# Token-major down projection with double-buffered output banks in the feed-forward phase, and a reordered prologue that moves work between engines

A Trainium2 kernel in raw Bass, reviewed for correctness before it was run.

## The reference

~~~python
import numpy as np
import jax
import jax.numpy as jnp
def _softmax(x, axis=-1):
    return jax.nn.softmax(x, axis=axis)
def _gelu(x):
    return jax.nn.gelu(x, approximate=True)
def _silu(x):
    return jax.nn.silu(x)
def _sigmoid(x):
    return jax.nn.sigmoid(x)
def _layernorm(x, axis=-1, eps=1e-05):
    m = jnp.mean(x, axis=axis, keepdims=True)
    v = jnp.var(x, axis=axis, keepdims=True)
    return (x - m) / jnp.sqrt(v + eps)
def _scatter_add(tgt, idx, src, axis=0):
    return tgt.at[idx].add(src)
def _segment_sum(src, seg, n):
    return jax.ops.segment_sum(src, seg, n)
kernel_name = 'mk_seq_postln_d1_jaxref_r8_d91f28'
def setup_inputs(seed: int=0):
    np.random.seed(seed)
    _w = jnp.asarray
    def _L0_attn_setup():
        import jax, jax.numpy as jnp
        import numpy as np
        HIDDEN = 256
        HEADS = 16
        HEAD_DIM = HIDDEN // HEADS
        NEG = -10000000000.0
        key = jax.random.key(seed)
        k1, k2, k3 = jax.random.split(key, 3)
        x = jax.random.normal(k1, (2, 256, HIDDEN), dtype=jnp.float32)
        w_qkv = jax.random.normal(k2, (HIDDEN, 3 * HIDDEN), dtype=jnp.float32) / np.sqrt(HIDDEN)
        w_out = jax.random.normal(k3, (HIDDEN, HIDDEN), dtype=jnp.float32) / np.sqrt(HIDDEN)
        return {'x': x, 'w_qkv': w_qkv, 'w_out': w_out}
    _L0_attn_in = _L0_attn_setup()
    def _L0_ffn_setup():
        import jax, jax.numpy as jnp
        import numpy as np
        E = 16
        D = 256
        H = 176
        HS = 2 * 176
        TOP_K = 6
        ROUTE_SCALE = 1.0
        key = jax.random.key(seed)
        ks = jax.random.split(key, 16)
        s = 0.02
        return {'x': jax.random.normal(ks[0], (4, 128, D), dtype=jnp.float32), 'gate_w': jax.random.normal(ks[1], (E, D), dtype=jnp.float32) * s, 'gate_b': jax.random.normal(ks[2], (E,), dtype=jnp.float32) * s, 'w1': jax.random.normal(ks[3], (E, H, D), dtype=jnp.float32) * s, 'b1': jax.random.normal(ks[4], (E, H), dtype=jnp.float32) * s, 'w2': jax.random.normal(ks[5], (E, D, H), dtype=jnp.float32) * s, 'b2': jax.random.normal(ks[6], (E, D), dtype=jnp.float32) * s, 'w3': jax.random.normal(ks[7], (E, H, D), dtype=jnp.float32) * s, 'b3': jax.random.normal(ks[8], (E, H), dtype=jnp.float32) * s, 'ws1': jax.random.normal(ks[9], (HS, D), dtype=jnp.float32) * s, 'bs1': jax.random.normal(ks[10], (HS,), dtype=jnp.float32) * s, 'ws2': jax.random.normal(ks[11], (D, HS), dtype=jnp.float32) * s, 'bs2': jax.random.normal(ks[12], (D,), dtype=jnp.float32) * s, 'ws3': jax.random.normal(ks[13], (HS, D), dtype=jnp.float32) * s, 'bs3': jax.random.normal(ks[14], (HS,), dtype=jnp.float32) * s}
    _L0_ffn_in = _L0_ffn_setup()
    _d = {'L0_attn_x': _L0_attn_in['x'], 'L0_attn_w_qkv': _L0_attn_in['w_qkv'], 'L0_attn_w_out': _L0_attn_in['w_out'], 'L0_ffn_gate_w': _L0_ffn_in['gate_w'], 'L0_ffn_gate_b': _L0_ffn_in['gate_b'], 'L0_ffn_w1': _L0_ffn_in['w1'], 'L0_ffn_b1': _L0_ffn_in['b1'], 'L0_ffn_w2': _L0_ffn_in['w2'], 'L0_ffn_b2': _L0_ffn_in['b2'], 'L0_ffn_w3': _L0_ffn_in['w3'], 'L0_ffn_b3': _L0_ffn_in['b3'], 'L0_ffn_ws1': _L0_ffn_in['ws1'], 'L0_ffn_bs1': _L0_ffn_in['bs1'], 'L0_ffn_ws2': _L0_ffn_in['ws2'], 'L0_ffn_bs2': _L0_ffn_in['bs2'], 'L0_ffn_ws3': _L0_ffn_in['ws3'], 'L0_ffn_bs3': _L0_ffn_in['bs3']}
    _x0 = _d['L0_attn_x']
    _d['L0_attn_x'] = jax.random.normal(jax.random.fold_in(jax.random.key(seed), 1), (8, 512, 256), dtype=_x0.dtype)
    del _x0
    return _d
def reference(L0_attn_x, L0_attn_w_qkv, L0_attn_w_out, L0_ffn_gate_w, L0_ffn_gate_b, L0_ffn_w1, L0_ffn_b1, L0_ffn_w2, L0_ffn_b2, L0_ffn_w3, L0_ffn_b3, L0_ffn_ws1, L0_ffn_bs1, L0_ffn_ws2, L0_ffn_bs2, L0_ffn_ws3, L0_ffn_bs3):
    def _L0_attn_ref(x, w_qkv, w_out):
        import jax, jax.numpy as jnp
        import numpy as np
        HIDDEN = 256
        HEADS = 16
        HEAD_DIM = HIDDEN // HEADS
        NEG = -10000000000.0
        b, s, _ = x.shape
        qkv = x @ w_qkv
        qkv = qkv.reshape(b, s, 3, HEADS, HEAD_DIM)
        q, k, v = (qkv[:, :, 0], qkv[:, :, 1], qkv[:, :, 2])
        scale = jnp.sqrt(jnp.float32(HEAD_DIM)).astype(x.dtype)
        q = q / scale
        scores = jnp.einsum('bqhd,bkhd->bhqk', q, k)
        causal_mask = jnp.arange(s)[:, None] >= jnp.arange(s)[None, :]
        scores = jnp.where(causal_mask[None, None], scores, NEG)
        attn = jax.nn.softmax(scores, axis=-1)
        out = jnp.einsum('bhqk,bkhd->bqhd', attn, v).reshape(b, s, HIDDEN)
        return out @ w_out
    def _L0_ffn_ref(x, gate_w, gate_b, w1, b1, w2, b2, w3, b3, ws1, bs1, ws2, bs2, ws3, bs3):
        import jax, jax.numpy as jnp
        import numpy as np
        E = 16
        D = 256
        H = 176
        HS = 2 * 176
        TOP_K = 6
        ROUTE_SCALE = 1.0
        shape = x.shape
        xf = x.reshape(-1, shape[-1])
        scores = xf @ gate_w.T
        probs = jax.nn.softmax(scores.astype(jnp.float32), axis=-1)
        biased = probs + gate_b
        _, idx = jax.lax.top_k(biased, TOP_K)
        weights = jnp.take_along_axis(probs, idx, axis=1) * ROUTE_SCALE
        weights = weights.astype(x.dtype)
        onehot = jax.nn.one_hot(idx, E, dtype=weights.dtype)
        cw = jnp.einsum('tk,tke->te', weights, onehot)
        def expert_step(y, params):
            W1, B1, W2, B2, W3, B3, c = params
            h = jax.nn.silu(xf @ W1.T + B1) * (xf @ W3.T + B3)
            out = h @ W2.T + B2
            return (y + c[:, None] * out, None)
        y0 = jnp.zeros_like(xf)
        y, _ = jax.lax.scan(expert_step, y0, (w1, b1, w2, b2, w3, b3, cw.T))
        z = jax.nn.silu(xf @ ws1.T + bs1) * (xf @ ws3.T + bs3) @ ws2.T + bs2
        return (y + z).reshape(shape)
    x = L0_attn_x
    x = _layernorm(x + _L0_attn_ref(x, L0_attn_w_qkv, L0_attn_w_out), axis=-1)
    x = _layernorm(x + _L0_ffn_ref(x, L0_ffn_gate_w, L0_ffn_gate_b, L0_ffn_w1, L0_ffn_b1, L0_ffn_w2, L0_ffn_b2, L0_ffn_w3, L0_ffn_b3, L0_ffn_ws1, L0_ffn_bs1, L0_ffn_ws2, L0_ffn_bs2, L0_ffn_ws3, L0_ffn_bs3), axis=-1)
    return x
_drawn_inputs = setup_inputs
def setup_inputs(seed=0):
    import zlib
    import numpy as np
    out = dict(_drawn_inputs(seed))
    spreads = {}
    factors = {'L0_ffn_gate_w': 8.0,
     'L0_ffn_gate_b': 8.0,
     'L0_ffn_w1': 8.0,
     'L0_ffn_b1': 8.0,
     'L0_ffn_w2': 8.0,
     'L0_ffn_b2': 26.424,
     'L0_ffn_w3': 8.0,
     'L0_ffn_b3': 8.0,
     'L0_ffn_ws1': 2.863,
     'L0_ffn_bs1': 23.304,
     'L0_ffn_ws2': 2.816,
     'L0_ffn_bs2': 14.499,
     'L0_ffn_ws3': 2.832,
     'L0_ffn_bs3': 25.831}
    for name, (base, spread) in spreads.items():
        noise = np.random.default_rng([zlib.crc32(name.encode()), seed]).standard_normal(out[name].shape)
        drawn = base * np.exp(spread * noise) if base else spread * noise
        out[name] = jnp.asarray(drawn.astype(out[name].dtype))
    for name, factor in factors.items():
        out[name] = (out[name] * factor).astype(out[name].dtype)
    return out
~~~

## The kernel before

This version passed the check below.

Parts that the change does not touch are left out, as marked.

~~~python
from contextlib import ExitStack
import numpy as np
import concourse.bass as bass
from concourse import mybir
P = 128
B, S, D = 8, 512, 256
HEADS, HD = 16, 16
E, H, HS, TOP_K = 16, 176, 352, 6
KD = D // P
QT = S // P
GH = 4
NG = HEADS // GH
SUBS = 8
STACK = 6 * HD
SHIFT_ROWS = 3
Q_BLOCKS = (0, 0, 0, 1, 1, 2)
K_BLOCKS = (0, 1, 2, 0, 1, 0)
FILLS = 11
HT = -(-(E * H + HS) // P)
HT_ROUTED = E * H // P
EPS = 1e-5
MASKED = -1e30
TAKEN = -3.0e38
TWO_ONES = float(np.array([0x3F803F80], np.uint32).view(np.float32)[0])
ABOVE_ALL = 3.3e38
PROB_FILLS = [(kt, (2 * pair + i,)) for kt in (0, 1) for pair in range(2) for i in range(2)] + [
    (kt, (2 * pair, 2 * pair + 1)) for kt in (2, 3) for pair in range(2)]
PROB_FILLS_OF_SUB = [(0, 1), (2, 3), (4, 5), (6, 7), (8,), (9,), (10,), (11,)]
SF = len(PROB_FILLS)
ST_BANKS = 3
assert SF % ST_BANKS == 0
SCORE_FILLS = (
    [(3, (h,)) for h in range(4)] + [(2, (h,)) for h in range(4)] + [(1, (0, 1)), (1, (2, 3)), (0, (0, 1, 2, 3))]
)
FILLS_OF_SUB = [(0, 1), (2,), (3, 4), (5,), (6, 7), (8,), (9,), (10,)]
MISC = {
# ... lines 37 to 41 left out
REST_AT = {(0, 1): 0, (0, 3): 1, (0, 5): 2, (0, 7): 3}
PARTS_AT = {(0, 2): 0, (0, 4): 1, (0, 6): 2, (1, 0): 3}
SUM_AT = {(1, 5): 0, (1, 7): 1}
STATS_AT = {(1, 6): 0, (2, 0): 1}
NORMALIZE_AT = {(2, 2): 0, (2, 3): 1}
ROUTE_AT = {(3, 1): 0, (3, 2): 1, (3, 3): 2, (3, 4): 3, (3, 5): 4}
ATTEND_AT = {0: 1, 1: 2, 2: 3}
SHIFT_AT = {(g, s): s - 2 for g in range(NG) for s in (2, 3)}
SPLIT_X_AT = (3, 4)
SOFTMAX_AT = (3, 2)
INVERSE_AT = (2, 1)
READ_AT, ROWS_AT, RECIP_AT, NORM_AT, ATTEND_FIRST_AT = 3, 4, 5, 6, 7
NEXT_BATCH = ("q0", "q1", "k0", "k1", "v0", "v1")
QK = NEXT_BATCH[:4]
BATCH_BEFORE = ("t0", "t1", "p0", "p1", "x0", "x1", "r", "c")
PROLOGUE = ["q0", "q1", "k0", "k1", "v0", "v1", "m"]
EPILOGUE = list(BATCH_BEFORE)
ROWS_TILE = 1
FIRST_W_AT = {(3, 4): 0, (3, 5): 1}
EPILOGUE_AT = {2: "t0", 3: "t1", 4: "p0", 5: "p1", 7: "x0", 8: "x1", 9: "r", 11: "c"}
INVERSE_TILE, NORMALIZE_TILE, SOFTMAX_TILE, STORE_X1_TILE, STORE_C_TILE = 5, 6, 10, 11, 12
W_AFTER_A = 16
# ... lines 64 to 70 left out
MISC_FIRST = [k for k in MISC if has(0, k[0], MISC[k])]
# ... lines 72 to 80 left out
FILLS_BEFORE_EPILOGUE = (
# ... lines 82 to 86 left out
def postln_layer(nc, xT, x, wqk, wv, wo, gw, gb, wt, b13, b2, out):
    fp32, f32r, bf16 = mybir.dt.float32, mybir.dt.float32r, mybir.dt.bfloat16
    ALU, ACT, AX = mybir.AluOpType, mybir.ActivationFunctionType, mybir.AxisListType
    ctx = ExitStack()
    phase_a = ExitStack()
    def sem(name):
        return ctx.enter_context(nc.semaphore(name))
    def sb(name, shape, dt=fp32, where=ctx):
        return where.enter_context(nc.sbuf_tensor(name, shape, dt))
    def sa(name, shape, dt=fp32):
        return sb(name, shape, dt, phase_a)
    with ctx:
        x1_d = nc.dram_tensor("x1_d", (B, P, QT, D), fp32).ap()
        x1T_d = nc.dram_tensor("x1T_d", (B, 2, P, KD, S), fp32).ap()
        c_d = nc.dram_tensor("c_d", (3, E, B, S), fp32).ap()
# ... lines 102 to 113 left out
        XT = [sa(f"xT_{n}", [P, KD, S], f32r) for n in ("hi", "lo")]
        WQK = [sa(f"wqk_{n}", [P, KD, 4, P], f32r) for n in ("hi", "lo")]
        WV = [sa(f"wv_{n}", [P, KD, D], f32r) for n in ("hi", "lo")]
# ... lines 117 to 129 left out
        WO = [sa(f"wo_{n}", [P, KD, D], f32r) for n in ("hi", "lo")]
        GW = sa("gw_hi_lo", [P, KD, 2 * E], f32r)
# ... lines 132 to 156 left out
        CT = [sb(f"cT_{n}", [2 * E + 1, S], f32r) for n in range(2)]
        bias = sb("bias13", [P, 2, HT])
        B2 = [sb(f"b2_{n}", [2 * E + 1, D], f32r) for n in ("hi", "lo")]
        c_all = [sb(f"c_all{n}", [P, S]) for n in range(2)]
        gated = [sb(f"gated{n}", [P, S]) for n in range(2)]
        hidden = [sb(f"hidden{n}", [P, S]) for n in range(2)]
        b2_raw = hidden[1][0:2 * E + 1, 0:D]
        h_hi = [sb(f"h_hi{n}", [P, S], f32r) for n in range(2)]
        h_lo = [sb(f"h_lo{n}", [P, S], f32r) for n in range(2)]
        w_all = sb("w_hi_lo", [P, HT, 2, 6, P], f32r)
        W = [w_all[:, :, n] for n in range(2)]
        X1T.append(sb("x1T_1", [P, 2, KD, S], f32r))
        y_T = sb("y_T", [P, KD, S])
        x1_b = sb("x1_b", [P, QT, D])
        psum = ctx.enter_context(nc.psum_tensor("psum", [P, 8, S], fp32))
        st = [psum[:, n, :] for n in range(ST_BANKS)]
        sm = [psum[:, 4 + n, :] for n in range(2)]
        ov = psum[:, 6, :]
        shared = [psum[:, n, :] for n in (3, 7)]
        shared_late = [psum[:, n, :] for n in (6, 7)]
        PROLOGUE_BANKS = [psum[:, n, :] for n in (0, 1, 2, 3, 6, 7)]
        u_ps = [psum[:, n, :] for n in range(2)]
        v_ps = [psum[:, 2 + n, :] for n in range(2)]
        y_ps = [psum[:, 4 + n, :] for n in range(2)]
        tr_ps = [psum[:, 6 + n, :] for n in range(2)]
        w_loaded = sem("w_loaded")
        gw_loaded = sem("gw_loaded")
        xT_loaded = sem("xT_loaded")
        xres_loaded = sem("xres_loaded")
        cleared = sem("cleared")
        ones_set = sem("ones_set")
        consts = sem("consts")
        w_hi_done = sem("w_hi_done")
        w_lo_done = sem("w_lo_done")
        xT_hi_done = sem("xT_hi_done")
# ... lines 192 to 233 left out
        gated_done = sem("gated_done")
        v_used = sem("v_used")
        hidden_done = sem("hidden_done")
        h_hi_done = sem("h_hi_done")
        h_lo_done = sem("h_lo_done")
        down_done = sem("down_done")
        y_T_done = sem("y_T_done")
        tr_full = sem("tr_full")
        y_sum = sem("y_sum")
        ln2_step = sem("ln2_step")
        rstd2_step = sem("rstd2_step")
        y_done = sem("y_done")
        out_stored = sem("out_stored")
        block = ctx.enter_context(nc.Block())
        PARTS3 = ((0, 0), (0, 1), (1, 0))
        LAST = B - 1
        STEPS_R = 10
        def settle(eng, passed):
            eng.sem_inc(passed, 1)
        def by_two(eng, body, first, second_last):
            with eng.Fori(0, (second_last - first + 1) // 2) as turn:
                for k in range(2):
                    body(2 * turn + (first + k), (first + k) % 2)
        @block.sync
        def _(sp):
            sp.dma_start(xT_raw[:], xT[0]).then_inc(xT_loaded, 16)
            sp.dma_start(wqk_raw, wqk).then_inc(w_loaded, 16)
            sp.dma_start(wv_raw, wv).then_inc(w_loaded, 16)
            sp.dma_start(wo_raw, wo).then_inc(w_loaded, 16)
            sp.dma_start(gw_raw[:], gw).then_inc(gw_loaded, 16)
            sp.dma_start(gate_b[:], gb).then_inc(gw_loaded, 16)
            def load_stack(nb, par):
                for n, (dst, blocks) in enumerate(((stack_q[par], Q_BLOCKS), (stack_k[par], K_BLOCKS))):
                    sp.wait_ge(part_l_done, 4 * nb + (2 * n + 2))
                    for j, part in enumerate(blocks):
                        sp.dma_start(dst[HD * j:HD * j + HD, :, :], parts[n][part][:]).then_inc(stack_loaded, 16)
            def load_shift(G, par, gpar, g):
                sp.wait_ge(shift_step, 4 * G + 4)
# ... lines 272 to 275 left out
            def iteration(b, par):
                last = isinstance(b, int) and b == LAST
                first = isinstance(b, int) and b == 0
                if not last:
                    sp.wait_ge(xT_lo_done, b + 2)
                    sp.dma_start(xT_raw[:], xT[b + 2]).then_inc(xT_loaded, 16)
                load_shift(4 * b + 1, par, 1, 1)
                if not last:
# ... lines 284 to 316 left out
            def load_chunk(c, par):
                sp.dma_start(X1T[par][:].bitcast(fp32), x1T_d[c].rearrange("n p k t -> p n k t")).then_inc(
                    x1T_loaded[par], 16)
                sp.dma_start(CT[par][0:E, :].bitcast(fp32), c_d[1, :, c, :]).then_inc(x1T_loaded[par], 16)
                sp.dma_start(CT[par][E:2 * E, :].bitcast(fp32), c_d[2, :, c, :]).then_inc(x1T_loaded[par], 16)
            def load_c_all(T, c, t, tpar):
                if not (isinstance(T, int) and T < 2):
                    sp.wait_ge(hidden_done, T - 1)
# ... lines 325 to 327 left out
                for e, lo, hi in ((first_e, 0, edge), (last_e, edge, P)):
                    sp.dma_start(c_all[tpar][lo:hi, :], c_d[0, e, c, :].partition_broadcast(hi - lo)).then_inc(
                        c_all_loaded[tpar], 16)
            def chunk(c, par):
                whole = isinstance(c, int)
                for t in range(HT_ROUTED):
                    if whole and c == 0 and t + 2 < HT:
                        load_w(t + 2)
                    load_c_all(HT * c + t, c, t, (par + t) % 2)
                    if whole and c == 0 and t == STORE_X1_TILE:
                        store_x1(LAST)
                    if whole and c == 0 and t == STORE_C_TILE:
                        store_c(LAST)
                    if t == 4 and not (whole and c == LAST):
                        if not (whole and c == 0):
                            sp.wait_ge(y_T_done, 2 * c)
                        load_chunk(c + 1, 1 - par)
                    if t == 9:
                        if not (whole and c == 0):
                            sp.wait_ge(y_done, c)
                            store_out(c - 1)
                            sp.wait_ge(out_stored, 16 * c)
                        sp.dma_start(x1_b[:], x1_d[c]).then_inc(x1b_loaded, 16)
                for t in range(HT_ROUTED, HT - 2):
                    if whole and c == 0:
                        load_w(t + 2)
            def store_out(c):
                sp.dma_start(out[c], x1_b[:]).then_inc(out_stored, 16)
            def load_first_chunk():
                sp.wait_ge(part_l_done, 4 * B)
                sp.wait_ge(stack_loaded, 192 * B)
                sp.wait_ge(xT_lo_done, B + 1)
                sp.wait_ge(st_full, SF * NG * LAST + 1)
                load_w(0)
# ... lines 362 to 366 left out
            for n, (dst, blocks) in enumerate(((stack_q[0], Q_BLOCKS), (stack_k[0], K_BLOCKS))):
                for bank in range(2):
                    sp.wait_ge(misc_free[bank], n + 1)
                for part, ready in enumerate((None, part_m_done, part_l_done)):
                    if ready:
                        sp.wait_ge(ready, 2 * n + 2)
                    for j in range(6):
                        if blocks[j] == part:
                            sp.dma_start(dst[HD * j:HD * j + HD, :, :], parts[n][part][:]).then_inc(
                                stack_loaded, 16)
            sp.wait_ge(xT_lo_done, 1)
            sp.dma_start(xT_raw[:], xT[1]).then_inc(xT_loaded, 16)
            load_shift(0, 0, 0, 0)
            iteration(0, 0)
# ... lines 381 to 391 left out
        def _(pe):
# ... lines 393 to 431 left out
            def attend(G, par, g, kt):
# ... lines 433 to 439 left out
                last.then_inc(pv_done, 1)
            def project_qk(misc, full, nb, tile):
                if tile == 0:
                    pe.wait_ge(xT_lo_done, nb + 1)
                three_pass(misc, lambda a, k: WQK[a][:, k, tile, :], lambda b, k: XT[b][:, k, :]).then_inc(
                    full, 1)
            def project_v(misc, full, f):
# ... lines 447 to 451 left out
            def transpose_max(misc, full, G, gpar):
                pe.wait_ge(sm_free, FILLS * G + FILLS)
                nc.tensor.transpose(misc[0:E, 0:P], rowmax[gpar][:].rearrange("p h q -> p (h q)"), ident[:]).then_inc(
                    full, 1)
            def transpose_out(G):
# ... lines 457 to 509 left out
            def iteration(b, par):
                whole = isinstance(b, int)
                for g in range(NG):
                    G = 4 * b + g
# ... lines 514 to 533 left out
            for n, stage in enumerate(PROLOGUE[:-1]):
                if stage in ("q0", "v0"):
                    pe.wait_ge(w_hi_done, 1 if stage == "q0" else 2)
                    pe.wait_ge(w_lo_done, 1 if stage == "q0" else 2)
                misc_stage(-1, 3, stage, (PROLOGUE_BANKS[n], misc_full[(n + 1) % 2]))
# ... lines 539 to 551 left out
            def epilogue(t):
# ... lines 553 to 557 left out
                if t in EPILOGUE_AT:
                    misc_stage(B, 0, EPILOGUE_AT[t], fill(epilogue_fill(EPILOGUE_AT[t]), shared_late))
            def up(T, t, par, tpar):
                for ps, full, used, first in ((u_ps, u_full, gated_done, 0), (v_ps, v_full, v_used, 2)):
                    if not (isinstance(T, int) and T < 2):
                        pe.wait_ge(used, T - 1)
                    three_pass(ps[tpar], lambda a, k: W[a][:, t, first + k, :],
                               lambda b, k: X1T[par][:, b, k, :]).then_inc(full, 1)
            def down(T, t, tpar):
                pe.wait_ge(h_lo_done, T + 1)
                for d in range(KD):
                    for n, (a, b) in enumerate(PARTS3):
                        last = nc.tensor.matmul(y_ps[d], W[a][:, t, 4 + d, :], (h_hi, h_lo)[b][tpar][:],
                                                start=t == 0 and n == 0, stop=False, skip_group_check=True)
                last.then_inc(down_done, 1)
            def down_bias(par):
                for d in range(KD):
                    for a in range(2):
                        last = nc.tensor.matmul(y_ps[d], B2[a][:, d * P:d * P + P], CT[par][:], start=False,
                                                stop=a == 1, skip_group_check=True)
                last.then_inc(down_done, 1)
            def y_rows(c, f):
                if f == 0:
                    pe.wait_ge(y_T_done, 2 * c + 2)
                for j in range(2):
                    for d in range(KD):
                        qt = 2 * f + j
                        last = nc.tensor.transpose(tr_ps[f][:, j * D + d * P:j * D + d * P + P],
                                                   y_T[:, d, qt * P:qt * P + P], ident[:])
                last.then_inc(tr_full, 1)
            def chunk(c, par):
                whole = isinstance(c, int)
                first = whole and c == 0
                for t in range(HT):
                    T = HT * c + t
                    if first:
                        pe.wait_ge(wt_hi, t + 1)
                        pe.wait_ge(wt_lo, t + 1)
                    if t == 0:
                        pe.wait_ge(x1T_loaded[par], (c + (2 - par)) * 24)
                    up(T, t, par, (par + t) % 2)
                    if t >= 2:
                        if t == 2 and not first:
                            pe.wait_ge(y_T_done, 2 * c)
                        down(T - 2, t - 2, (par + t) % 2)
                    elif not first:
                        down(T - 2, HT - 2 + t, (par + t) % 2)
                        if t == 1:
                            pe.wait_ge(b2_step, 3)
                            down_bias(1 - par)
                    if not first and t in (4, 5):
                        y_rows(c - 1, t - 4)
                    if first:
                        epilogue(t)
            for n in range(2):
                pe.wait_ge(misc_free[(FILLS_BEFORE_EPILOGUE - n) % 2], fill_of(FILLS_BEFORE_EPILOGUE - n)[1])
            pe.wait_ge(exp_done, SF * NG * B)
            chunk(0, 0)
            by_two(pe, chunk, 1, LAST - 1)
            chunk(LAST, LAST % 2)
            for t in (HT - 2, HT - 1):
                T = HT * LAST + t
                down(T, t, T % 2)
            down_bias(LAST % 2)
            for f in range(2):
                y_rows(LAST, f)
        @block.scalar
        def _(act):
            def copy(dst, src, scale=1.0):
                return nc.scalar.activation(dst, src, ACT.Copy, scale=scale)
            def probabilities(G, s):
                for f in PROB_FILLS_OF_SUB[s]:
                    kt, heads = PROB_FILLS[f]
                    n, width = len(heads), S - kt * P
                    act.wait_ge(st_full, SF * G + (f + 1))
                    if not (isinstance(G, int) and G == 0):
                        act.wait_ge(pv_done, 4 * G + (kt - 3))
                    nc.scalar.activation(probs[kt][:, heads[0]:heads[0] + n, :],
                                         st[f % ST_BANKS][:, 0:n * width].rearrange("p (h t) -> p h t", h=n),
                                         ACT.Exp).then_inc(exp_done, 1)
            def split_w(t):
                if t == W_AFTER_A:
                    act.wait_ge(x1_stored, 48 * B)
                    act.wait_ge(c_stored, 48 * B)
                act.wait_ge(wt_loaded[t % 2], 16 * (t // 2 + 1))
                copy(W[0][:, t], w_raw[t % 2][:]).then_inc(wt_hi, 1)
            def split_x(nb):
                act.wait_ge(xT_loaded, 16 * (nb + 1))
                copy(XT[0][:], xT_raw[:]).then_inc(xT_hi_done, 1)
            def transposed(misc, k):
                copy(t_hi[:, k, :], misc)
                return copy(t_raw[:, k, :], misc)
            def misc_stage(b, g, stage, no, misc=None):
# ... lines 651 to 653 left out
                bank, count = no
                act.wait_ge(misc_full[bank], count)
                if misc is None:
                    misc = shared[bank]
                if stage in QK:
# ... lines 659 to 661 left out
                    if tile == 0 and not (isinstance(b, int) and b == -1):
                        act.wait_ge(stack_loaded, 192 * (b + 1))
                    if not (isinstance(m, int) and m < 2):
                        act.wait_ge(part_l_done, m - 1)
                    copy(parts[tile // 2][0][:, tile % 2, :], misc, scale)
                    copy(rest[:, tile % 2, :], misc, scale).then_inc(misc_free[bank], 1)
                elif stage[0] == "v":
                    f = int(stage[1])
                    dst = values[(b + 1) % 2 if isinstance(b, int) else g][:, 2 * f:2 * f + 2, :, 0:HD]
                    copy(dst, misc.rearrange("p (q h d) -> p q h d", q=2, h=HEADS)).then_inc(misc_free[bank], 1)
                elif stage == "m":
                    G = 4 * b + (g + 1)
                    if not (isinstance(G, int) and G == 0):
                        act.wait_ge(shift_step, 4 * G)
                    copy(shift[:], misc[0:E, 0:P], -1.0).then_inc(misc_free[bank], 1)
                elif stage[0] == "t":
                    k = int(stage[1])
                    if k == 0:
                        act.wait_ge(tail_free, t + 1)
                    transposed(misc, k).then_inc(misc_free[bank], 1)
                elif stage[0] == "x":
                    k = int(stage[1])
                    act.wait_ge(t_lo_done, 4 * t + (k + 1))
                    transposed(misc, k).then_inc(misc_free[bank], 1)
                elif stage == "c":
                    copy(cT_hi[:], misc[0:E, :])
                    copy(cT_raw[:], misc[0:E, :]).then_inc(misc_free[bank], 1)
            def middle_part(nb, tile):
                act.wait_ge(rest_done, 4 * nb + (tile + 1))
                copy(parts[tile // 2][1][:, tile % 2, :], rest[:, tile % 2, :]).then_inc(part_m_done, 1)
            def read_attn(G):
                act.wait_ge(pv_done, 4 * G + 4)
                if not (isinstance(G, int) and G == 0):
                    act.wait_ge(recip_done, G)
                copy(attn_T[:], ov).then_inc(attn_T_done, 1)
            def router_softmax(t):
                act.wait_ge(router_step, STEPS_R * t + 3)
                nc.scalar.activation(expo[:], logits[:], ACT.Exp).then_inc(router_exp, 1)
            def iteration(b, par):
                whole = isinstance(b, int)
                for g in range(NG):
                    G = 4 * b + g
                    for s in range(SUBS):
# ... lines 705 to 710 left out
                        if (g, s) in PARTS_AT and not (whole and b == LAST):
                            middle_part(b + 1, PARTS_AT[g, s])
                        if (g, s) == SOFTMAX_AT and not (whole and b == 0):
                            router_softmax(b - 1)
                        if (g, s) == SPLIT_X_AT and not (whole and b == LAST):
                            split_x(b + 2)
                        if whole and b == LAST and (g, s) in FIRST_W_AT:
                            split_w(FIRST_W_AT[g, s])
            split_x(0)
            act.wait_ge(w_loaded, 48)
            copy(WQK[0][:].rearrange("p k t m -> p (k t m)"), wqk_raw).then_inc(w_hi_done, 1)
            copy(WV[0][:].rearrange("p k n -> p (k n)"), wv_raw).then_inc(w_hi_done, 1)
            copy(WO[0][:].rearrange("p k n -> p (k n)"), wo_raw).then_inc(w_hi_done, 1)
            act.wait_ge(gw_loaded, 32)
            copy(GW[:, :, 0:E], gw_raw[:]).then_inc(w_hi_done, 1)
            for n, stage in enumerate(PROLOGUE[:-1]):
                misc_stage(-1, 0, stage, fill_of(n + 1), PROLOGUE_BANKS[n])
                if stage in ("q1", "k1"):
                    middle_part(0, n - 1)
                    middle_part(0, n)
            split_x(1)
            misc_stage(-1, 3, "m", fill_of(len(PROLOGUE)))
            act.wait_ge(w_lo_done, 4)
            iteration(0, 0)
            by_two(act, iteration, 1, LAST - 1)
            iteration(LAST, LAST % 2)
            def epilogue(t):
# ... lines 738 to 741 left out
                if t in EPILOGUE_AT:
                    no = epilogue_fill(EPILOGUE_AT[t])
                    misc_stage(B, 0, EPILOGUE_AT[t], no, shared_late[no[0]])
            def silu(T, t, tpar):
                act.wait_ge(u_full, T + 1)
                if not (isinstance(T, int) and T < 2):
                    act.wait_ge(v_used, T - 1)
                nc.scalar.activation(gated[tpar][:], u_ps[tpar], ACT.Silu, bias=bias[:, 0, t:t + 1]).then_inc(
                    gated_done, 1)
            def read_y(c):
                act.wait_ge(down_done, (HT + 1) * (c + 1))
                for d in range(KD):
                    copy(y_T[:, d, :], y_ps[d]).then_inc(y_T_done, 1)
            def high(c, t, tpar):
                T = HT * c + t
                act.wait_ge(hidden_done, T + 1)
                if not (isinstance(T, int) and T < 2):
                    act.wait_ge(down_done, (HT + 1) * c + (t - 1 if t >= 2 else t - 2))
                copy(h_hi[tpar][:], hidden[tpar][:]).then_inc(h_hi_done, 1)
            def chunk(c, par):
                first = isinstance(c, int) and c == 0
                for t in range(HT):
                    if t == 2 and not first:
                        read_y(c - 1)
                    if first and t + 2 < HT:
                        split_w(t + 2)
                    silu(HT * c + t, t, (par + t) % 2)
                    if not (first and t == 0):
                        high(c, t - 1, (par + t + 1) % 2)
                    if first:
                        epilogue(t)
            act.wait_ge(small_loaded, 32)
            copy(B2[0][:], b2_raw).then_inc(b2_step, 1)
            chunk(0, 0)
            by_two(act, chunk, 1, LAST - 1)
            chunk(LAST, LAST % 2)
            high(LAST, HT - 1, (LAST + HT - 1) % 2)
            read_y(LAST)
        @block.vector
        def _(dve):
            def split_w(t):
                dve.wait_ge(wt_hi, t + 1)
                nc.vector.tensor_tensor(W[1][:, t], w_raw[t % 2][:], W[0][:, t].bitcast(fp32),
                                        ALU.subtract).then_inc(wt_lo, 1)
            def maxima(G, g, f, gpar):
                qt, heads = SCORE_FILLS[f]
# ... lines 788 to 820 left out
            def banks_of(b):
                return shared_late if isinstance(b, int) and b == B else shared
            def rest_of(nb, tile, no):
                dve.wait_ge(misc_free[no[0]], no[1])
                nc.vector.tensor_tensor(rest[:, tile % 2, :], rest[:, tile % 2, :],
                                        parts[tile // 2][0][:, tile % 2, :], ALU.subtract).then_inc(rest_done, 1)
            def split_shift(G, gpar, no, step):
                high, mid, low = shift_parts[gpar]
# ... lines 829 to 833 left out
                elif step == 1:
                    dve.wait_ge(shift_step, 4 * G + 1)
                    nc.vector.tensor_tensor(shift_rest[:], shift[:], high[:], ALU.subtract).then_inc(shift_step, 1)
                elif step == 2:
                    dve.wait_ge(shift_step, 4 * G + 2)
                    nc.vector.tensor_copy(mid[:], shift_rest[:]).then_inc(shift_step, 1)
                else:
                    dve.wait_ge(shift_step, 4 * G + 3)
                    nc.vector.tensor_tensor(low[:], shift_rest[:], mid[:], ALU.subtract).then_inc(shift_step, 1)
            def rows_recip(G):
                dve.wait_ge(rows_full, G + 1)
# ... lines 845 to 853 left out
            def route(t, no, part):
# ... lines 855 to 862 left out
                elif part == 1:
# ... lines 864 to 866 left out
                    nc.vector.tensor_tensor(logits[:], logits[:], top[:].unsqueeze(2).to_broadcast([P, QT, E]),
                                            ALU.subtract).then_inc(router_step, 1)
                elif part == 2:
                    dve.wait_ge(router_exp, t + 1)
# ... lines 871 to 895 left out
            def iteration(b, par):
                whole = isinstance(b, int)
                for g in range(NG):
                    G = 4 * b + g
# ... lines 900 to 955 left out
            for n, ((hi, lo), raw, names) in enumerate(
                    ((WQK, wqk_raw, "p k t m -> p (k t m)"), (WV, wv_raw, "p k n -> p (k n)"),
                     (WO, wo_raw, "p k n -> p (k n)"))):
                dve.wait_ge(w_hi_done, n + 1)
                nc.vector.tensor_tensor(lo[:].rearrange(names), raw, hi[:].bitcast(fp32).rearrange(names),
                                        ALU.subtract).then_inc(w_lo_done, 1)
            dve.wait_ge(w_hi_done, 4)
            nc.vector.tensor_tensor(GW[:, :, E:2 * E], gw_raw[:], GW[:, :, 0:E].bitcast(fp32),
                                    ALU.subtract).then_inc(w_lo_done, 1)
            for tile in range(4):
                rest_of(0, tile, fill_of(tile + 1))
            ones(1)
            for G in range(2):
                for f in range(FILLS):
                    maxima(G, G, f, G)
                    if G == 1 and f in (2, 3, 4, 5):
                        split_shift(0, 0, fill_of(len(PROLOGUE)), f - 2)
            iteration(0, 0)
            by_two(dve, iteration, 1, LAST - 1)
            iteration(LAST, LAST % 2)
            def hide(c, T, t, tpar):
                dve.wait_ge(gated_done, T + 1)
                dve.wait_ge(v_full, T + 1)
# ... lines 979 to 984 left out
                if routed:
                    par0 = (tpar - t) % 2
                    own = [n for n in range(HT_ROUTED) if (par0 + n) % 2 == tpar]
                    half = HT_ROUTED // 2
                    dve.wait_ge(c_all_loaded[tpar], 32 * (c * half) + 32 * (own.index(t) + 1))
                    nc.vector.tensor_tensor(hidden[tpar][:], hidden[tpar][:], c_all[tpar][:],
                                            ALU.mult).then_inc(hidden_done, 1)
                else:
                    settle(dve, passed_dve)
                    dve.engine_nop().then_inc(hidden_done, 1)
            def add_x1(c, f):
                dve.wait_ge(tr_full, 2 * c + (f + 1))
                dve.wait_ge(x1b_loaded, 16 * (c + 1))
                nc.vector.tensor_tensor(x1_b[:, 2 * f:2 * f + 2, :], tr_ps[f].rearrange("p (q d) -> p q d", q=2),
                                        x1_b[:, 2 * f:2 * f + 2, :], ALU.add).then_inc(y_sum, 1)
                dve.wait_ge(y_sum, 2 * c + (f + 1))
                layer_norm_stats(x1_b, f, ln2_step, 4 * c)
            def finish(c):
                dve.wait_ge(rstd2_step, 2 * c + 2)
                normalize(x1_b, y_done)
            def chunk(c, par):
                first = isinstance(c, int) and c == 0
                for t in range(HT):
                    if first and t + 2 < HT:
                        split_w(t + 2)
                    hide(c, HT * c + t, t, (par + t) % 2)
                    if not first and t in (4, 5):
                        add_x1(c - 1, t - 4)
                    if not first and t == 7:
                        finish(c - 1)
                    if first:
                        epilogue(t)
            dve.wait_ge(b2_step, 1)
            nc.vector.tensor_tensor(B2[1][:], b2_raw, B2[0][:].bitcast(fp32), ALU.subtract).then_inc(b2_step, 1)
            for n in range(2):
                last = nc.vector.memset(CT[n][2 * E:2 * E + 1, :].bitcast(fp32), 1.0)
            last.then_inc(b2_step, 1)
            chunk(0, 0)
            by_two(dve, chunk, 1, LAST - 1)
            chunk(LAST, LAST % 2)
            for f in range(2):
                add_x1(LAST, f)
            finish(LAST)
        @block.gpsimd
        def _(pool):
            def mask(G, kt):
                pool.wait_ge(exp_done, SF * G + (4, 8, 10, 12)[kt])
                settle(pool, passed_pool)
                diag = probs[kt][:, :, 0:P]
                nc.gpsimd.affine_select(out=diag, in_=diag, pattern=[[0, GH], [1, P]], compare_op=ALU.is_ge,
                                        fill=0.0, base=0, channel_multiplier=-1).then_inc(mask_done, 1)
            def split_x(nb):
                pool.wait_ge(xT_hi_done, nb + 1)
                nc.gpsimd.tensor_tensor(XT[1][:], xT_raw[:], XT[0][:].bitcast(fp32), ALU.subtract).then_inc(
                    xT_lo_done, 1)
            def misc_stage(b, g, stage, no):
                t = b - 1
                if stage[0] in "tx":
                    k = int(stage[1])
                    pool.wait_ge(misc_free[no[0]], no[1])
                    nc.gpsimd.tensor_tensor(t_lo[:, k, :], t_raw[:, k, :], t_hi[:, k, :].bitcast(fp32),
                                            ALU.subtract).then_inc(t_lo_done, 1)
                elif stage == "c":
                    pool.wait_ge(misc_free[no[0]], no[1])
                    nc.gpsimd.tensor_tensor(cT_lo[:], cT_raw[:], cT_hi[:].bitcast(fp32), ALU.subtract).then_inc(
                        cT_lo_done, 1)
            def last_part(nb, tile):
                part, half = parts[tile // 2], tile % 2
                pool.wait_ge(part_m_done, 4 * nb + (tile + 1))
                nc.gpsimd.tensor_tensor(part[2][:, half, :], rest[:, half, :], part[1][:, half, :],
                                        ALU.subtract).then_inc(part_l_done, 1)
            def inverse_std(ready, step, c):
                pool.wait_ge(ready, 4 * c + 4)
# ... lines 1058 to 1061 left out
            def iteration(b, par):
                whole = isinstance(b, int)
                for g in range(NG):
                    G = 4 * b + g
                    for s in range(SUBS):
# ... lines 1067 to 1075 left out
                        if (g, s) == SPLIT_X_AT and not (whole and b == LAST):
                            split_x(b + 2)
            nc.gpsimd.memset(ident[:], 0.0).then_inc(cleared, 1)
            nc.gpsimd.memset(ident_bf[:], 0.0).then_inc(cleared, 1)
            nc.gpsimd.memset(causal[:], 0.0).then_inc(cleared, 1)
# ... lines 1081 to 1083 left out
            pool.wait_ge(cleared, 6)
            for m in (ident, ident_bf):
                nc.gpsimd.affine_select(out=m[:], in_=m[:], pattern=[[-1, P]], compare_op=ALU.not_equal, fill=1.0,
                                        base=0, channel_multiplier=1).then_inc(consts, 1)
            nc.gpsimd.affine_select(out=causal[:], in_=causal[:], pattern=[[-1, P]], compare_op=ALU.is_ge,
                                    fill=MASKED, base=0, channel_multiplier=1).then_inc(consts, 1)
            for n in range(2):
                nc.gpsimd.memset(values[n][:, :, :, HD:HD + 1], 1.0).then_inc(consts, 1)
            split_x(0)
            for tile in range(4):
                last_part(0, tile)
            split_x(1)
            iteration(0, 0)
            by_two(pool, iteration, 1, LAST - 1)
            iteration(LAST, LAST % 2)
            def epilogue(t):
                if t in EPILOGUE_AT:
                    misc_stage(B, 0, EPILOGUE_AT[t], epilogue_fill(EPILOGUE_AT[t]))
                if t == INVERSE_TILE:
                    inverse_std(ln_step, rstd_step, LAST)
            def low(T, tpar):
                pool.wait_ge(h_hi_done, T + 1)
                nc.gpsimd.tensor_tensor(h_lo[tpar][:], hidden[tpar][:], h_hi[tpar][:].bitcast(fp32),
                                        ALU.subtract).then_inc(h_lo_done, 1)
            def chunk(c, par):
                first = isinstance(c, int) and c == 0
# ... lines 1110 to 1152 left out
def kernel(**inputs):
# ... lines 1154 to 1157 left out
    for name, a in laid_out(inputs).items():
        a = np.ascontiguousarray(a)
        arrays[f"in_{name}"] = a
        args[name] = nc.dram_tensor(f"in_{name}", a.shape, mybir.dt.from_np(a.dtype), kind="ExternalInput").ap()
    args["out"] = nc.dram_tensor("out_0", (B, P, QT, D), mybir.dt.float32, kind="ExternalOutput").ap()
# ... lines 1163 to 1166 left out
~~~

## The change

The down projection now uses the hidden activations as the stationary operand and W2 as the 256-column moving operand, so its result lands in PSUM with tokens on the partitions. This removes the `y_T` copy, the TensorE transposes and their two semaphores. The freed banks give each chunk parity its own pair of output banks, and VectorE adds the residual straight from PSUM. In the prologue, `wqk` loads first on its own semaphore, and VectorE takes over the first low part of `XT` and the first middle parts, so the first projections start sooner.

~~~diff
--- before.py
+++ after.py
@@ -165,9 +165,8 @@
         h_lo = [sb(f"h_lo{n}", [P, S], f32r) for n in range(2)]
         w_all = sb("w_hi_lo", [P, HT, 2, 6, P], f32r)
         W = [w_all[:, :, n] for n in range(2)]
         X1T.append(sb("x1T_1", [P, 2, KD, S], f32r))
-        y_T = sb("y_T", [P, KD, S])
         x1_b = sb("x1_b", [P, QT, D])
         psum = ctx.enter_context(nc.psum_tensor("psum", [P, 8, S], fp32))
         st = [psum[:, n, :] for n in range(ST_BANKS)]
         sm = [psum[:, 4 + n, :] for n in range(2)]
@@ -176,10 +175,10 @@
         shared_late = [psum[:, n, :] for n in (6, 7)]
         PROLOGUE_BANKS = [psum[:, n, :] for n in (0, 1, 2, 3, 6, 7)]
         u_ps = [psum[:, n, :] for n in range(2)]
         v_ps = [psum[:, 2 + n, :] for n in range(2)]
-        y_ps = [psum[:, 4 + n, :] for n in range(2)]
-        tr_ps = [psum[:, 6 + n, :] for n in range(2)]
+        y_ps = [psum[:, 4 + 2 * n:6 + 2 * n, :] for n in range(2)]
+        wqk_loaded = sem("wqk_loaded")
         w_loaded = sem("w_loaded")
         gw_loaded = sem("gw_loaded")
         xT_loaded = sem("xT_loaded")
         xres_loaded = sem("xres_loaded")
@@ -236,10 +235,8 @@
         hidden_done = sem("hidden_done")
         h_hi_done = sem("h_hi_done")
         h_lo_done = sem("h_lo_done")
         down_done = sem("down_done")
-        y_T_done = sem("y_T_done")
-        tr_full = sem("tr_full")
         y_sum = sem("y_sum")
         ln2_step = sem("ln2_step")
         rstd2_step = sem("rstd2_step")
         y_done = sem("y_done")
@@ -255,10 +252,10 @@
                 for k in range(2):
                     body(2 * turn + (first + k), (first + k) % 2)
         @block.sync
         def _(sp):
+            sp.dma_start(wqk_raw, wqk).then_inc(wqk_loaded, 16)
             sp.dma_start(xT_raw[:], xT[0]).then_inc(xT_loaded, 16)
-            sp.dma_start(wqk_raw, wqk).then_inc(w_loaded, 16)
             sp.dma_start(wv_raw, wv).then_inc(w_loaded, 16)
             sp.dma_start(wo_raw, wo).then_inc(w_loaded, 16)
             sp.dma_start(gw_raw[:], gw).then_inc(gw_loaded, 16)
             sp.dma_start(gate_b[:], gb).then_inc(gw_loaded, 16)
@@ -339,9 +336,9 @@
                     if whole and c == 0 and t == STORE_C_TILE:
                         store_c(LAST)
                     if t == 4 and not (whole and c == LAST):
                         if not (whole and c == 0):
-                            sp.wait_ge(y_T_done, 2 * c)
+                            sp.wait_ge(down_done, (HT + 1) * c)
                         load_chunk(c + 1, 1 - par)
                     if t == 9:
                         if not (whole and c == 0):
                             sp.wait_ge(y_done, c)
@@ -562,30 +559,24 @@
                     if not (isinstance(T, int) and T < 2):
                         pe.wait_ge(used, T - 1)
                     three_pass(ps[tpar], lambda a, k: W[a][:, t, first + k, :],
                                lambda b, k: X1T[par][:, b, k, :]).then_inc(full, 1)
-            def down(T, t, tpar):
+            def tokens(ps, qt):
+                return ps[:, qt // 2, qt % 2 * D:qt % 2 * D + D]
+            def down(T, t, par, tpar):
                 pe.wait_ge(h_lo_done, T + 1)
-                for d in range(KD):
+                for qt in range(QT):
                     for n, (a, b) in enumerate(PARTS3):
-                        last = nc.tensor.matmul(y_ps[d], W[a][:, t, 4 + d, :], (h_hi, h_lo)[b][tpar][:],
+                        last = nc.tensor.matmul(tokens(y_ps[par], qt), (h_hi, h_lo)[a][tpar][:, qt * P:qt * P + P],
+                                                W[b][:, t, 4:6, :].rearrange("p d n -> p (d n)"),
                                                 start=t == 0 and n == 0, stop=False, skip_group_check=True)
                 last.then_inc(down_done, 1)
             def down_bias(par):
-                for d in range(KD):
+                for qt in range(QT):
                     for a in range(2):
-                        last = nc.tensor.matmul(y_ps[d], B2[a][:, d * P:d * P + P], CT[par][:], start=False,
-                                                stop=a == 1, skip_group_check=True)
+                        last = nc.tensor.matmul(tokens(y_ps[par], qt), CT[par][:, qt * P:qt * P + P], B2[a][:],
+                                                start=False, stop=a == 1, skip_group_check=True)
                 last.then_inc(down_done, 1)
-            def y_rows(c, f):
-                if f == 0:
-                    pe.wait_ge(y_T_done, 2 * c + 2)
-                for j in range(2):
-                    for d in range(KD):
-                        qt = 2 * f + j
-                        last = nc.tensor.transpose(tr_ps[f][:, j * D + d * P:j * D + d * P + P],
-                                                   y_T[:, d, qt * P:qt * P + P], ident[:])
-                last.then_inc(tr_full, 1)
             def chunk(c, par):
                 whole = isinstance(c, int)
                 first = whole and c == 0
                 for t in range(HT):
@@ -596,18 +587,14 @@
                     if t == 0:
                         pe.wait_ge(x1T_loaded[par], (c + (2 - par)) * 24)
                     up(T, t, par, (par + t) % 2)
                     if t >= 2:
-                        if t == 2 and not first:
-                            pe.wait_ge(y_T_done, 2 * c)
-                        down(T - 2, t - 2, (par + t) % 2)
+                        down(T - 2, t - 2, par, (par + t) % 2)
                     elif not first:
-                        down(T - 2, HT - 2 + t, (par + t) % 2)
+                        down(T - 2, HT - 2 + t, 1 - par, (par + t) % 2)
                         if t == 1:
                             pe.wait_ge(b2_step, 3)
                             down_bias(1 - par)
-                    if not first and t in (4, 5):
-                        y_rows(c - 1, t - 4)
                     if first:
                         epilogue(t)
             for n in range(2):
                 pe.wait_ge(misc_free[(FILLS_BEFORE_EPILOGUE - n) % 2], fill_of(FILLS_BEFORE_EPILOGUE - n)[1])
@@ -616,12 +603,10 @@
             by_two(pe, chunk, 1, LAST - 1)
             chunk(LAST, LAST % 2)
             for t in (HT - 2, HT - 1):
                 T = HT * LAST + t
-                down(T, t, T % 2)
+                down(T, t, LAST % 2, T % 2)
             down_bias(LAST % 2)
-            for f in range(2):
-                y_rows(LAST, f)
         @block.scalar
         def _(act):
             def copy(dst, src, scale=1.0):
                 return nc.scalar.activation(dst, src, ACT.Copy, scale=scale)
@@ -715,20 +700,18 @@
                         if (g, s) == SPLIT_X_AT and not (whole and b == LAST):
                             split_x(b + 2)
                         if whole and b == LAST and (g, s) in FIRST_W_AT:
                             split_w(FIRST_W_AT[g, s])
+            act.wait_ge(wqk_loaded, 16)
+            copy(WQK[0][:].rearrange("p k t m -> p (k t m)"), wqk_raw).then_inc(w_hi_done, 1)
             split_x(0)
-            act.wait_ge(w_loaded, 48)
-            copy(WQK[0][:].rearrange("p k t m -> p (k t m)"), wqk_raw).then_inc(w_hi_done, 1)
+            act.wait_ge(w_loaded, 32)
             copy(WV[0][:].rearrange("p k n -> p (k n)"), wv_raw).then_inc(w_hi_done, 1)
             copy(WO[0][:].rearrange("p k n -> p (k n)"), wo_raw).then_inc(w_hi_done, 1)
             act.wait_ge(gw_loaded, 32)
             copy(GW[:, :, 0:E], gw_raw[:]).then_inc(w_hi_done, 1)
             for n, stage in enumerate(PROLOGUE[:-1]):
                 misc_stage(-1, 0, stage, fill_of(n + 1), PROLOGUE_BANKS[n])
-                if stage in ("q1", "k1"):
-                    middle_part(0, n - 1)
-                    middle_part(0, n)
             split_x(1)
             misc_stage(-1, 3, "m", fill_of(len(PROLOGUE)))
             act.wait_ge(w_lo_done, 4)
             iteration(0, 0)
@@ -747,12 +730,8 @@
                 if not (isinstance(T, int) and T < 2):
                     act.wait_ge(v_used, T - 1)
                 nc.scalar.activation(gated[tpar][:], u_ps[tpar], ACT.Silu, bias=bias[:, 0, t:t + 1]).then_inc(
                     gated_done, 1)
-            def read_y(c):
-                act.wait_ge(down_done, (HT + 1) * (c + 1))
-                for d in range(KD):
-                    copy(y_T[:, d, :], y_ps[d]).then_inc(y_T_done, 1)
             def high(c, t, tpar):
                 T = HT * c + t
                 act.wait_ge(hidden_done, T + 1)
                 if not (isinstance(T, int) and T < 2):
@@ -760,10 +739,8 @@
                 copy(h_hi[tpar][:], hidden[tpar][:]).then_inc(h_hi_done, 1)
             def chunk(c, par):
                 first = isinstance(c, int) and c == 0
                 for t in range(HT):
-                    if t == 2 and not first:
-                        read_y(c - 1)
                     if first and t + 2 < HT:
                         split_w(t + 2)
                     silu(HT * c + t, t, (par + t) % 2)
                     if not (first and t == 0):
@@ -775,9 +752,8 @@
             chunk(0, 0)
             by_two(act, chunk, 1, LAST - 1)
             chunk(LAST, LAST % 2)
             high(LAST, HT - 1, (LAST + HT - 1) % 2)
-            read_y(LAST)
         @block.vector
         def _(dve):
             def split_w(t):
                 dve.wait_ge(wt_hi, t + 1)
@@ -958,13 +934,20 @@
                      (WO, wo_raw, "p k n -> p (k n)"))):
                 dve.wait_ge(w_hi_done, n + 1)
                 nc.vector.tensor_tensor(lo[:].rearrange(names), raw, hi[:].bitcast(fp32).rearrange(names),
                                         ALU.subtract).then_inc(w_lo_done, 1)
+                if n == 0:
+                    dve.wait_ge(xT_hi_done, 1)
+                    nc.vector.tensor_tensor(XT[1][:], xT_raw[:], XT[0][:].bitcast(fp32), ALU.subtract).then_inc(
+                        xT_lo_done, 1)
             dve.wait_ge(w_hi_done, 4)
             nc.vector.tensor_tensor(GW[:, :, E:2 * E], gw_raw[:], GW[:, :, 0:E].bitcast(fp32),
                                     ALU.subtract).then_inc(w_lo_done, 1)
             for tile in range(4):
                 rest_of(0, tile, fill_of(tile + 1))
+                dve.wait_ge(rest_done, tile + 1)
+                nc.vector.tensor_copy(parts[tile // 2][1][:, tile % 2, :], rest[:, tile % 2, :]).then_inc(
+                    part_m_done, 1)
             ones(1)
             for G in range(2):
                 for f in range(FILLS):
                     maxima(G, G, f, G)
@@ -991,12 +974,13 @@
                                             ALU.mult).then_inc(hidden_done, 1)
                 else:
                     settle(dve, passed_dve)
                     dve.engine_nop().then_inc(hidden_done, 1)
-            def add_x1(c, f):
-                dve.wait_ge(tr_full, 2 * c + (f + 1))
+            def add_x1(c, f, par):
+                dve.wait_ge(down_done, (HT + 1) * (c + 1))
                 dve.wait_ge(x1b_loaded, 16 * (c + 1))
-                nc.vector.tensor_tensor(x1_b[:, 2 * f:2 * f + 2, :], tr_ps[f].rearrange("p (q d) -> p q d", q=2),
+                nc.vector.tensor_tensor(x1_b[:, 2 * f:2 * f + 2, :],
+                                        y_ps[par][:, f, :].rearrange("p (q d) -> p q d", q=2),
                                         x1_b[:, 2 * f:2 * f + 2, :], ALU.add).then_inc(y_sum, 1)
                 dve.wait_ge(y_sum, 2 * c + (f + 1))
                 layer_norm_stats(x1_b, f, ln2_step, 4 * c)
             def finish(c):
@@ -1008,9 +992,9 @@
                     if first and t + 2 < HT:
                         split_w(t + 2)
                     hide(c, HT * c + t, t, (par + t) % 2)
                     if not first and t in (4, 5):
-                        add_x1(c - 1, t - 4)
+                        add_x1(c - 1, t - 4, 1 - par)
                     if not first and t == 7:
                         finish(c - 1)
                     if first:
                         epilogue(t)
@@ -1022,9 +1006,9 @@
             chunk(0, 0)
             by_two(dve, chunk, 1, LAST - 1)
             chunk(LAST, LAST % 2)
             for f in range(2):
-                add_x1(LAST, f)
+                add_x1(LAST, f, LAST % 2)
             finish(LAST)
         @block.gpsimd
         def _(pool):
             def mask(G, kt):
@@ -1088,9 +1072,8 @@
             nc.gpsimd.affine_select(out=causal[:], in_=causal[:], pattern=[[-1, P]], compare_op=ALU.is_ge,
                                     fill=MASKED, base=0, channel_multiplier=1).then_inc(consts, 1)
             for n in range(2):
                 nc.gpsimd.memset(values[n][:, :, :, HD:HD + 1], 1.0).then_inc(consts, 1)
-            split_x(0)
             for tile in range(4):
                 last_part(0, tile)
             split_x(1)
             iteration(0, 0)
~~~

## The check

The check is the build for the chip, then a run in the instruction-level simulator with its race detector on. The run must end, and the outputs must be finite and agree with the reference within bounds. The ways it can end:

A. it passes
B. a data race: two accesses to the same memory (SBUF, PSUM or DRAM) that nothing orders, a PSUM bank conflict among them
C. a semaphore race: a wait that different increments can meet, or an increment or clear that is not ordered with a wait and can change what the wait sees
D. deadlock or hang: instructions wait on each other for ever, whether the build finds the cycle, the simulator stops, or the run times out
E. NaN or inf turns up in an output or on the way
F. wrong values: finite, but they differ from the reference by more than the check allows
G. a read of memory that was never written or still holds another tile's data, or an access out of bounds
H. the build refuses the kernel: no space, an operand or instruction that the hardware rules do not allow, or a check of the builder such as low-precision accumulation
I. the chip stops the program with an error

## The review, before the run

**Accumulation flags in `down` (least trust).** Before, `y_ps[d]` was one bank holding one accumulation group of 512 columns. Now `y_ps[par]` is two banks. `tokens` returns `ps[:, qt // 2, qt % 2 * D:qt % 2 * D + D]`, so qt 0 and 1 share one bank and qt 2 and 3 share the other, on all 128 partitions. Each group stays open from t = 0 through 25 tiles to `down_bias`.

The flag is still `start=t == 0 and n == 0`, now raised once per `qt`. The Trainium skill's PSUM page says a starting matmul clears the written-bits of the whole 2 KiB bank in the quadrants it writes, without clearing data. A later non-starting matmul overwrites where the bit is clear.

Trace of one bank:
- t=0, qt=0: n=0 starts and sets the bits of columns 0–255. n=1 and n=2 add.
- t=0, qt=1: n=0 starts and clears all 512 columns' bits, then sets 256–511. n=1 and n=2 add.
- t=1, qt=0, n=0: `start=False`, but the bits of columns 0–255 are clear, so the matmul overwrites the t=0 sum. Later passes add correctly.
- t=1, qt=1: the bits are set, so it adds correctly.

Token blocks 0 and 2, half of every chunk, therefore lose hidden tile 0. That tile is expert 0's first 128 of 176 hidden units. `skip_group_check=True` removes the group check that might have objected.

The loss is not small. With w1, w3 and w2 at spread 0.16 and unit-variance input, pre-activations have spread about 2.6. An expert output is several units before its routing weight. Expert 0 is in the top 6 for roughly a third of tokens, so normalised outputs move far beyond rounding. All values stay finite. The flag should be raised only for the first `qt` in each bank.

**Bank reuse.** Chunk c writes `y_ps[par]` from t=2. The earlier reader is `add_x1(c-2)`, on VectorE in chunk c-1 at t=4 and 5. `pe.wait_ge(h_lo_done, T + 1)` reaches back through GpSimd and ScalarE to `hidden_done` of chunk c, tile 0, which VectorE issues later. This is ordered. The epilogue's use of banks 6 and 7 ends in chunk 0, and the same chain orders it before chunk 1 writes them.

**`down_done` counts.** There are 25 `down` plus one `down_bias`, so 26 per chunk. `add_x1` waits for 26(c+1). The sync engine waits for 26c before reloading `X1T[1-par]` and `CT[1-par]`; `down_bias` of chunk c-1 is the last reader of `CT[1-par]` and comes after the last `up` that reads `X1T[1-par]`. ScalarE's `high` counts are unchanged and still match. There is no cycle.

**Shapes.** K is hidden, M is 128 tokens, N is 256, within one bank. `PARTS3` is symmetric under the operand swap. Bias uses K=33. `add_x1` takes one PSUM input, and token order qt·128+p matches `x1_b`. HT=25 is odd, so `(par + t) % 2` is still T's parity.

**Prologue.** `w_loaded` now counts two DMAs, so 32 is right. VectorE's first `xT_lo_done` precedes GpSimd's second through the `xT[1]` load and ScalarE's split. VectorE makes four `part_m_done` increments. ScalarE's fifth waits for `rest_done` 5, which VectorE issues later. `rest` is reused only behind `part_l_done`, now reached through VectorE's copy. VectorE waits for `rest_done` before reading its own result.

**Allocation.** Dropping `y_T` moves `x1_b` down 4 KiB, and `x1_b` is first loaded at t=9 of chunk 0. An overlap with a phase-A buffer still live in the epilogue would be a race. `x1T_1`, directly below, is already loaded at t=4 without a wait, so the region is probably free. The omitted lines prevent full proof.

Chances: A 5%, B 4%, C 2%, D 2%, E 1%, F 84%, G 1%, H 1%, I 0%.

Forecast: F

## The result

The version gave wrong values.

~~~text
output 0 (8, 512, 256): relative error 1.550e-01 (under 2e-2 is asked for); farthest at (2, 339, 146): 0.6405764818191528 for -3.41740083694458
~~~

## The repair

A later version passed the same check. Against the failing version:

~~~diff
--- before.py
+++ after.py
@@ -562,19 +562,19 @@
                                lambda b, k: X1T[par][:, b, k, :]).then_inc(full, 1)
             def tokens(ps, qt):
                 return ps[:, qt // 2, qt % 2 * D:qt % 2 * D + D]
             def down(T, t, par, tpar):
                 pe.wait_ge(h_lo_done, T + 1)
                 for qt in range(QT):
                     for n, (a, b) in enumerate(PARTS3):
                         last = nc.tensor.matmul(tokens(y_ps[par], qt), (h_hi, h_lo)[a][tpar][:, qt * P:qt * P + P],
                                                 W[b][:, t, 4:6, :].rearrange("p d n -> p (d n)"),
-                                                start=t == 0 and n == 0, stop=False, skip_group_check=True)
+                                                start=t == 0 and n == 0 and qt % 2 == 0, stop=False, skip_group_check=True)
                 last.then_inc(down_done, 1)
             def down_bias(par):
                 for qt in range(QT):
                     for a in range(2):
                         last = nc.tensor.matmul(tokens(y_ps[par], qt), CT[par][:, qt * P:qt * P + P], B2[a][:],
                                                 start=False, stop=a == 1, skip_group_check=True)
                 last.then_inc(down_done, 1)
             def chunk(c, par):
                 whole = isinstance(c, int)
~~~

## Why

The fault is the start flag in the rewritten `down`. The matmul still carries `start=t == 0 and n == 0`, but the loop around it is now `for qt in range(QT)`, and two values of `qt` share a bank.

`tokens` gives `ps[:, qt // 2, qt % 2 * D:qt % 2 * D + D]` with D = 256. Each bank holds 512 fp32 columns, so qt 0 and 1 fill one bank of `y_ps[par]`, and qt 2 and 3 the other. Every write covers all 128 partitions. In the version before, `y_ps[d]` was a whole bank with one 512-column group, so one start per `d` was one start per bank.

For qt 0 and 1 the order of events is this:

- t = 0, qt 0: pass n = 0 starts, clears the bank's written-bits, writes columns 0–255 and sets their bits. Passes 1 and 2 add.
- t = 0, qt 1: pass n = 0 starts again and clears the bits of all 512 columns. The data of columns 0–255 stays, but its bits are now clear. The three passes fill columns 256–511 and set their bits.
- t = 1, qt 0: pass n = 0 has `start=False` and finds clear bits, so it overwrites the t = 0 sum. Passes 1 and 2 add to the new value.
- t = 1, qt 1: the bits are set, and it adds as intended.

The same happens with qt 2 and 3. Token blocks 0 and 2 of every chunk lose all three passes of hidden tile 0, and the other 24 tiles and the bias are added correctly. Nothing reads unwritten memory and every value is finite. The result is therefore a plain numerical miss: a relative error of 1.550e-01 where under 2e-2 is asked for.

The farthest element is at token 339, and 339 // 128 = 2. That is one of the two blocks predicted to be damaged, if the output keeps token order qt·128 + p. The causal mask over 128-wide diagonal blocks fits that order, but the final reshape is among the lines left out.

The repair changes one expression: `start=t == 0 and n == 0 and qt % 2 == 0`. Now only qt 0 and qt 2 start. Each clears its whole bank, including the bits that the other half kept from the bank's earlier use. The first pass of qt 1 or 3 then has no start, finds clear bits, overwrites the old data and sets the bits. TensorE executes these matmuls in program order, so the start comes first. At t = 1 both halves have their bits set and add.

This cures the arithmetic. `skip_group_check=True` stands in both versions, and no check was relaxed.

Nothing else differs between the failing and the passing version. The operand swap, the alternation of `y_ps[par]` between chunks, the waits on `down_done`, the removal of `y_T`, `wqk_loaded` and the prologue work moved to VectorE all passed the check unchanged. None of them is the fault.

The run gives one error figure and one position. It does not show a map of wrong tokens, so the confinement to blocks 0 and 2, and to tile 0, comes from the code. Whether the check would have refused the groups without `skip_group_check=True` was not run.

## On a chip

Yes, it would do harm: the Trainium skill's page "PSUM — Partial Sum Buffer" reports, as measured on trn2, that a second starting matmul in the same bank and quadrants clears the first group's bits, that the first group's next matmul then overwrites its partial sum, and that no error is raised. The chip would return wrong numbers with a clean status; this kernel was not run on one.

## The review in hindsight

The review named the cause and the letter. The deciding step was to turn `tokens` into bank numbers and note that "qt 0 and 1 share one bank and qt 2 and 3 share the other". It then followed the written-bits through t = 0 and t = 1 pass by pass, which showed that the first pass of t = 1, qt 0 overwrites a partial sum instead of adding to it.

It then asked whether losing one of 25 hidden tiles would exceed the bound. It estimated the size from the weight factors rather than taking it for granted. The cure it stated, raising the flag "only for the first `qt` in each bank", is what the repair does.

The remaining places it examined, namely bank reuse, `down_done` counts, the shapes, the prologue and the moved `x1_b`, stayed as they were in the version that passed. The small chance left to a race at `x1_b` was fair, since the lines on its neighbours are left out.

## What to carry to other kernels

When a change of layout puts several accumulation groups into one PSUM bank, count the starting matmuls per bank and quadrant, not per group. While the groups are open together, only the first matmul issued in a given bank and quadrant may start there; the other groups, on disjoint columns, begin by overwriting where the bits are clear. Follow the written-bits from the first contraction step into the second, because in this kernel the loss appears there, and with `skip_group_check=True` in this kernel only the comparison with the reference caught it.
